# A change to a kernel

A Trainium2 kernel in Tile. Each change is traced through the code before it is run; then its result is given, and at the end why.

## The kernel

This version passes the check below. Parts that the changes do not touch are left out, as marked.

~~~python
from contextlib import ExitStack
import concourse.bass as bass
import concourse.tile as tile
from concourse.ap import dram_disjoint_views
from concourse import mybir
from concourse.masks import make_identity
from concourse._compat import with_exitstack
F32 = mybir.dt.float32
U32 = mybir.dt.uint32
BF16 = mybir.dt.bfloat16
AF = mybir.ActivationFunctionType
ALU = mybir.AluOpType
AX = mybir.AxisListType
PSUM = bass.MemoryType.PSUM
DRAM = bass.MemoryType.DRAM
P = 128
TOPK = 4
PER = P - 3
BIG = float(2**23)
@with_exitstack
def kernel_body(
    ctx: ExitStack,
# ... lines 23 to 36 left out
):
    nc = tc.nc
    N, D = x.shape
    assert D == P
    T = -(-N // P)
    TAIL = N - (T - 1) * P
    KBS = [(k0, min(512, N - k0)) for k0 in range(0, N, 512)]
    NKB = len(KBS)
    GROUPS = [(t, min(t + 4, T)) for t in range(0, T, 4)]
    L0_RES = 5
    TAIL_RES = 6
    def width(t):
        return TAIL if t == T - 1 else P
    def cols(t):
        return slice(t * P, t * P + width(t))
    consts = ctx.enter_context(tc.tile_pool(name="consts", bufs=1))
    keep = ctx.enter_context(tc.tile_pool(name="keep", bufs=1))
    small = ctx.enter_context(tc.tile_pool(name="small", bufs=2))
    lay = ctx.enter_context(tc.tile_pool(name="lay", bufs=1))
    big_open = ExitStack()
    big = big_open.enter_context(tc.tile_pool(name="big", bufs=4))
    dram = ctx.enter_context(tc.tile_pool(name="dram", bufs=1, space=DRAM))
    ps_s = ctx.enter_context(tc.tile_pool(name="ps_s", bufs=2, space=PSUM))
    ps_a = ctx.enter_context(tc.tile_pool(name="ps_a", bufs=1, space=PSUM))
    def pin(ins):
        return tc.keep_in_program_order(ins)
    class Ordered:
        def __init__(self, engine):
            self.engine = engine
        def __getattr__(self, name):
            return lambda *a, **k: pin(getattr(self.engine, name)(*a, **k))
# ... lines 68 to 70 left out
    def chunk(i):
        if i in resident:
            return resident[i]
        if i >= T - pools["n"]:
            c = resident[i] = pools["res"].tile([P, N + 1], F32, name=f"res{i}")
        else:
            c = big.tile([P, N + 1], F32, name="chunk", tag="big")
        pin(nc.sync.dma_start(c[: width(i), :N], adjT[i * P : i * P + width(i), :]))
        if i == T - 1:
            pools["apart"] = True
        return c
    def last_rows():
        pools["apart"] = False
        for g in range(1, 4):
            pin(
                nc.sync.dma_start(
                    resident[T - 1][32 * g : 32 * g + TAIL, :N], adjT[(T - 1) * P :, :]
                )
            )
    def spread(y, queue):
        for g in range(1, 4):
            queue.dma_start(y[32 * g : 32 * g + TAIL, T - 1, :], y[:TAIL, T - 1, :])
    COLS = [(0, 2), (2, 4), (4, 8), (8, 12), (12, 16), (16, 20), (20, T)]
    HELD = 29
    AGAIN = 12
    LAST_ROWS = 16
    BANKWISE = 18
    rows_open = ExitStack()
    l0 = ExitStack()
    kept = l0.enter_context(tc.tile_pool(name="l0_kept", bufs=1))
    first_pass = ExitStack()
    blocks = first_pass.enter_context(tc.tile_pool(name="blocks", bufs=1, side="right"))
    held = blocks.tile([P, HELD, 512], F32, name="held")
    tail = blocks.tile([P, N], F32, name="tail")
    xs = keep.tile([P, T, D], F32, name="xs")
    nc.vector.memset(xs[:, T - 1, :], 0.0)
    def load_x(t0, t1):
        pin(
            nc.sync.dma_start(
                xs[:, t0:t1, :], x[t0 * P : t1 * P, :].rearrange("(t p) f -> p t f", p=P)
            )
        )
# ... lines 113 to 115 left out
    def take(i, b):
        if i < BANKWISE and free_late and not (b == 1 and len(free) > T - 1 - BANKWISE):
            return free_late.pop(0)
        return free.pop(0)
    def give(i, b):
        box, k = places.pop((i, b))
        (free if box is held else free_late).append((box, k))
# ... lines 123 to 126 left out
        runs = []
# ... lines 128 to 135 left out
        for box, k, tiles in runs:
# ... lines 137 to 144 left out
    def load_uppers(c):
        t0, t1 = COLS[c]
        e = t1 * P
        for i in range(t0, min(t1, T - 1)):
            r = slice(i * P, (i + 1) * P)
            if i < LAST_ROWS:
                u = uppers[i] = big.tile([P, N + 1], F32, name="upper", tag="big")
                pin(nc.sync.dma_start(u[:, e:N], adjT[r, e:]))
                if i >= AGAIN:
                    pin(nc.sync.dma_start(u[:, :512], adjT[r, :512]))
                continue
            if i == LAST_ROWS:
                uppers["last"] = big.tile([P, N + 1], F32, name="upper", tag="big")
            o = KBS[-1][1] * (i - LAST_ROWS)
            pin(nc.sync.dma_start(uppers["last"][:, o : o + KBS[-1][1]], adjT[r, KBS[-1][0] :]))
            places[i, 0] = box, k = take(i, 0)
            pin(nc.sync.dma_start(box[:, k, :], adjT[r, :512]))
    def load_tail(g):
        pin(nc.sync.dma_start(tail[32 * g : 32 * g + TAIL, :], adjT[(T - 1) * P :, :]))
    for t0, t1 in ((0, 4), (4, 12), (12, T - 1)):
        load_x(t0, t1)
    pin(nc.sync.dma_start(xs[:TAIL, T - 1, :], x[(T - 1) * P :, :]))
    load_columns(0)
    load_tail(0)
    load_uppers(0)
    load_columns(1)
    ident = consts.tile([P, P], F32, name="ident")
    make_identity(nc, ident)
    ones = consts.tile([P, P], F32, name="ones")
    nc.vector.memset(ones, 1.0)
    ln_eps = consts.tile([P, 1], F32, name="ln_eps")
    nc.vector.memset(ln_eps, 1e-5)
    d2_eps = consts.tile([P, 1], F32, name="d2_eps")
    nc.vector.memset(d2_eps, 1e-10)
    def load_w(name, w):
        t = consts.tile([P, P], F32, name=name)
        nc.gpsimd.dma_start(t, w)
        return t
    def load_b(name, b):
        t = consts.tile([P, P], F32, name=name)
        nc.gpsimd.dma_start(t, bass.AP(tensor=b.tensor, offset=b.offset, ap=[[0, P], [1, P]]))
        return t
    w1, w2 = load_w("w1", l0_w1), load_w("w2", l0_w2)
# ... lines 188 to 191 left out
    a_nat = consts.tile([P, 2], F32, name="a_nat")
    with nc.allow_non_contiguous_dma(reason="256 elements"):
        nc.gpsimd.dma_start(
            a_nat, bass.AP(tensor=l1_a.tensor, offset=l1_a.offset, ap=[[1, P], [P, 2]])
        )
    ident_b = consts.tile([P, P], BF16, name="ident_b")
    nc.vector.tensor_copy(ident_b, ident)
    ones_b = consts.tile([P, P], BF16, name="ones_b")
    nc.vector.memset(ones_b, 1.0)
    node_id = consts.tile([P, T], F32, name="node_id")
    nc.gpsimd.iota(node_id, [[P, T]], base=0, channel_multiplier=1, allow_small_or_imprecise_dtypes=True)
    behind = consts.tile([P, T], F32, name="behind")
    nc.gpsimd.iota(behind[:, : T - 1], [[-P, T - 1]], base=N - P + 1, channel_multiplier=0, allow_small_or_imprecise_dtypes=True)
    nc.vector.memset(behind[:, T - 1 :], 1.0)
    forty = consts.tile([P, 1], F32, name="forty")
    nc.vector.memset(forty, 40.0)
    tri = consts.tile([P, P], BF16, name="tri")
    nc.gpsimd.affine_select(
        out=tri, in_=ones_b, pattern=[[-1, P]], compare_op=ALU.is_ge, fill=0.0, base=0, channel_multiplier=1
    )
    pick = ident[:, 0:2]
    minus_b = consts.tile([P, 32], BF16, name="minus_b")
    nc.vector.memset(minus_b, -1.0)
    order_d = dram.tile([P * T, 2], F32, name="order_d")
    nowhere = consts.tile([P, T, 2], F32, name="nowhere")
    nc.vector.memset(nowhere[:, :, 0:1], 1e6)
    nc.vector.memset(nowhere[:, :, 1:2], -1e5)
    nc.vector.memset(nowhere[0:1, 0, 0:1], 0.0)
    nc.vector.memset(nowhere[0:1, 0, 1:2], 88.0)
    source = consts.tile([P, 2], F32, name="source")
    nc.vector.tensor_scalar(
        source[:, 0:1], ident[:, 2:3], -1.0, 1.0, op0=ALU.mult, op1=ALU.add
    )
    nc.vector.tensor_scalar(source[:, 1:2], source[:, 0:1], -1.0, None, op0=ALU.mult)
    nc.gpsimd.dma_start(order_d.rearrange("(p t) c -> p t c", t=T), nowhere)
    LAST = -(-(N - (T - 1) * PER + 4) // 16) * 16
    HALF = KBS[NKB // 2][0]
    table = dram.tile([P * (T - 1) + LAST, N], F32, name="table")
    knot_at = dram.tile([T * PER, 1], F32, name="knot_at")
    turn = [0]
    def evacuate(dst, src):
        turn[0] ^= 1
        if turn[0]:
            nc.vector.tensor_copy(dst, src)
        else:
            nc.scalar.copy(dst, src)
    def acc(b):
        return ps_a.tile([P, 512], F32, name=f"acc{b}")
    def warm(p, n):
        for _ in range(n):
            pin(
                nc.tensor.matmul(
                    p, ident_b, ident_b[:, None, :].to_broadcast([P, 4, P]), start=True, stop=True
                )
            )
    def span(g):
        return slice(GROUPS[g][0] * P, min(GROUPS[g][1] * P, N))
    def layernorm_relu(dst, g):
        t0, t1 = GROUPS[g]
        n = t1 - t0
        st = small.tile([P, 4, 6], F32, name="ln_st")
        mv = small.tile([P, 4, 2], F32, name="ln_mv")
        rs = small.tile([P, 4], F32, name="ln_rs")
        for t in range(t0, t1):
            nc.vector.bn_stats(st[:, t - t0, :], xs[:, t, :])
            nc.vector.bn_aggr(mv[:, t - t0, :], st[:, t - t0, :])
        root = nc.scalar.activation(rs[:, :n], mv[:, :n, 1], AF.Sqrt, bias=ln_eps)
        nc.vector.reciprocal(rs[:, :n], rs[:, :n])
        nm = small.tile([P, 4], F32, name="ln_nm")
# ... lines 261 to 263 left out
        for t in range(t0, t1):
            o = t - t0
            nc.scalar.activation(
# ... lines 267 to 269 left out
                scale=rs[:, o : o + 1],
                bias=nm[:, o : o + 1],
            )
        return root
    def scale_nodes(dst, src, v, t0, t1):
        nc.vector.tensor_tensor(
            dst[:, t0:t1, :],
            src[:, t0:t1, :],
            v[:, t0:t1, None].to_broadcast([P, t1 - t0, D]),
            ALU.mult,
        )
    def inv_sqrt(name, v):
        r = small.tile([P, T], F32, name=name + "_s")
        nc.scalar.activation(r, v, AF.Sqrt)
        d = keep.tile([P, T], F32, name=name)
        nc.vector.reciprocal(d, r)
        return d
    def transposed(dst, src, g, copy=evacuate):
        t0, t1 = GROUPS[g]
        p = ps_s.tile([P, 512], F32, name="ps")
        for t in range(t0, t1):
            o = (t - t0) * P
            nc.tensor.transpose(
                p[:, o : o + width(t)], src[: width(t), t, :], ident[: width(t), : width(t)]
            )
        copy(dst[:, span(g)], p[:, : span(g).stop - span(g).start])
    def node_product(srcT, w, g, use, behind=False):
        t0, t1 = GROUPS[g]
        p = ps_s.tile([P, 4, P], F32, name="ps")
# ... lines 299 to 309 left out
    def aggregate(y, done, more=None, kept=0, back=1, first=1):
        out = [acc(b) for b in range(NKB)]
        last = T - pools["n"]
        def product(i, b):
            k0, n = KBS[b]
            r = slice(32 * (b % 4), 32 * (b % 4) + TAIL) if i == T - 1 else slice(0, P)
            nc.tensor.matmul(
                out[b][:, :n],
                y[r, i, :],
                chunk(i)[r, k0 : k0 + n],
                start=(i == 0),
                stop=(i == T - 2),
            )
# ... lines 323 to 347 left out
    NG = len(GROUPS)
    degs = keep.tile([P, T], F32, name="degs")
    nc.vector.memset(degs, 1.0)
    h0 = lay.tile([P, T, D], F32, name="h0", tag="Z")
    h0T = lay.tile([P, N], F32, name="h0T", tag="T")
    y1 = lay.tile([P, T, D], F32, name="y1", tag="Y")
    hw2 = lay.tile([P, T, D], F32, name="hw2", tag="H")
# ... lines 355 to 357 left out
    def normed0(g):
        t0, t1 = GROUPS[g]
        n = t1 - t0
        st = small.tile([P, 4, 6], F32, name="ln_st")
        mv = small.tile([P, 4, 2], F32, name="ln_mv")
        rs = small.tile([P, 4], F32, name="ln_rs")
        nm = small.tile([P, 4], F32, name="ln_nm")
# ... lines 365 to 386 left out
    def turned0(g):
        t0, t1 = GROUPS[g]
        p = acc(g % 2)
        for t in range(t0, t1):
            o = (t - t0) * P
            pe.transpose(
                p[:, o : o + width(t)], h0[: width(t), t, :], ident[: width(t), : width(t)]
            )
        return p
    def weighted0(g):
        t0, t1 = GROUPS[g]
        for x_, (dst, w) in enumerate(((y1, w1), (hw2, w2))):
# ... lines 399 to 408 left out
    quarters = consts.tile([P, 1], F32, name="quarters")
# ... lines 410 to 412 left out
    totals = lay.tile([P, N], F32, name="totals", tag="U")
    dinv = keep.tile([P, T], F32, name="dinv")
    root = small.tile([P, T], F32, name="dinv_s")
    sums = {}
    SUMMED = 3
    def ones_sum(c, i):
        if c not in sums:
            sums[c] = ps_s.tile([P, 512], F32, name="ps")
# ... lines 421 to 433 left out
    def finish(c):
        t0, t1 = COLS[c]
        p = ps_s.tile([P, 512], F32, name="ps")
# ... lines 437 to 458 left out
    def add(dst, src):
        dve.tensor_tensor(dst, dst, src, ALU.add)
# ... lines 461 to 473 left out
    def add_columns(c):
        t0, t1 = COLS[c]
        b, o = t0 // 4, P * (t0 % 4)
        e = min(t1 * P, N)
        for i in range(t0, T - 1):
            box, k = places[i, b]
            add(totals[:, t0 * P : e], box[:, k, o : o + e - t0 * P])
    begun = set()
    s1 = []
    def product(i, b, last=False):
        if not s1:
            s1.extend(acc(x_) for x_ in range(NKB))
        k0, n = KBS[b]
# ... lines 487 to 504 left out
        for x_, (lhs, rhs, o) in enumerate(parts_):
# ... lines 506 to 531 left out
    for n_, tag in enumerate("ZT"):
        more = lay.tile([P, 5, 512], F32, name=f"more{n_}", tag=tag)
        free_late.extend((more, k) for k in range(5))
    AHEAD = {0: 2, 1: 2, 2: 3, 3: 4, 4: 4}
# ... lines 536 to 548 left out
        for x_, (i, b) in enumerate(steps):
# ... lines 550 to 570 left out
    for x_, (i, b) in enumerate(steps):
# ... lines 572 to 574 left out
    uT = lay.tile([P, N], F32, name="u1T", tag="U")
    z = lay.tile([P, T, D], F32, name="z", tag="Z")
    zT = lay.tile([P, N], F32, name="zT", tag="T")
    sq = keep.tile([P, T, 1], F32, name="sq")
    parts = [kept.tile([P, 4, 4, 32], BF16, name=f"parts{i}") for i in range(2)]
    for v in parts:
        nc.vector.memset(v, 0.0)
    rest = kept.tile([P, T, 2], F32, name="rest")
    sq_rows = kept.tile([P, N], BF16, name="sq_rows")
    nc.vector.memset(z[:, T - 1, :], 0.0)
    def make_z(t, p):
        w = width(t)
        nc.vector.scalar_tensor_tensor(
            z[:w, t, :], p, dinv[:w, t : t + 1], b1[:w, :], op0=ALU.mult, op1=ALU.add
        )
    def z_natural(g):
        t0, t1 = GROUPS[g]
        p = ps_s.tile([P, 4, P], F32, name="ps")
        for t in range(t0, t1):
            pe.transpose(p[: width(t), t - t0, :], uT[:, cols(t)], ident)
        for t in range(t0, t1):
            make_z(t, p[: width(t), t - t0, :])
        zv = z[:, t0:t1, :]
        nc.vector.scalar_tensor_tensor(zv, zv, 0.1, zv, op0=ALU.mult, op1=ALU.max)
        for t in range(t0, t1):
            junk = small.tile([P, D], F32, name="junk")
            nc.scalar.activation(junk, z[:, t, :], AF.Square, accum_out=sq[:, t, :])
    def z_turned(g):
        t0, t1 = GROUPS[g]
        p = ps_s.tile([P, 512], F32, name="ps")
# ... lines 605 to 614 left out
        def four(v):
            return v.to_broadcast([P, n, 4])
# ... lines 617 to 638 left out
    BANKS = (NKB - 1, *range(NKB - 1))
    for x_ in range(NKB + 3):
# ... lines 641 to 650 left out
    res_rows = rows_open.enter_context(tc.tile_pool(name="rows", bufs=1, side="right"))
    res = l0.enter_context(tc.tile_pool(name="l0_res", bufs=1))
# ... lines 653 to 656 left out
    top_v = res.tile([P, T, 8], F32, name="top_v")
    top_i = res.tile([P, T, 8], U32, name="top_i")
    LATE = T - 5
    strips = []
    nc.vector.memset(top_v[:, T - 1, :], 0.0)
    def strip(t):
        if t in (LATE, T - 2, T - 1):
            i = T - L0_RES + (LATE, T - 2, T - 1).index(t)
            return res_rows.tile([P, N + 1], F32, name=f"strip{t}", tag=f"res{i}")[:, :N]
        if t > LATE:
            return lay.tile([P, N], F32, name=f"strip{t}", tag="UZ"[t - LATE - 1])
        return big.tile([P, N + 1], F32, name="strip", tag="big")[:, :N]
# ... lines 669 to 698 left out
    near_u = res.tile([P, T, TOPK], U32, name="near_u")
    near_t = small.tile([P, T, TOPK], U32, name="near_t")
    def row_numbers(w, t0, t1):
        i, q, u = (v[:w, t0:t1, :TOPK] for v in (top_i, near_t, near_u))
        nc.vector.tensor_scalar(q, i, 7, None, op0=ALU.logical_shift_right)
        nc.vector.tensor_scalar(u, i, 127, None, op0=ALU.bitwise_and)
        nc.vector.scalar_tensor_tensor(u, u, float(T), q, op0=ALU.mult, op1=ALU.add)
    def find_last(t):
        w = width(t)
        pin(nc.vector.max_index(top_i[:w, t, :], top_v[:w, t, :], strips[t][:w, :]))
    sim = res.tile([P, T, TOPK], F32, name="sim")
# ... lines 710 to 714 left out
    pin(nc.vector.tensor_scalar(sim, sim, 0.0, None, op0=ALU.max))
    nc.scalar.activation(sim, sim, AF.Ln, bias=d2_eps)
    nc.scalar.activation(sim, sim, AF.Exp, scale=0.5)
    nc.scalar.activation(sim, sim, AF.Exp, scale=-0.5)
    row_numbers(P, 0, LATE)
    deg2 = small.tile([P, T, 1], F32, name="deg2")
    pin(nc.vector.tensor_reduce(deg2, sim, AX.X, ALU.add))
    deg2s = small.tile([P, T], F32, name="deg2s")
    pin(nc.vector.tensor_tensor(deg2s, deg2[:, :, 0], degs, ALU.add))
    dinv2 = keep.tile([P, T], F32, name="dinv2")
    nc.scalar.activation(deg2s, deg2s, AF.Ln)
    nc.scalar.activation(dinv2, deg2s, AF.Exp, scale=-0.5)
    warm(acc(5), 16)
    y2 = lay.tile([P, T, D], F32, name="y2", tag="Y")
    ydr = dram.tile([P * T, D], F32, name="ydr")
# ... lines 730 to 748 left out
    wgT = consts.tile([P, P], F32, name="wgT")
    wga = consts.tile([P, 2], F32, name="wga")
    rep = consts.tile([P, P], F32, name="rep")
    wrow = consts.tile([P, P], F32, name="wrow")
    p = ps_s.tile([P, 512], F32, name="ps")
    pin(nc.tensor.transpose(p[:, :P], wg, ident))
    nc.vector.tensor_copy(wgT, p[:, :P])
    p = ps_s.tile([P, 512], F32, name="ps")
# ... lines 757 to 765 left out
    simd = res.tile([P, T, TOPK], F32, name="simd")
# ... lines 767 to 769 left out
    near_p = res.tile([P, 1], U32, name="near_p")
    simd_p = res.tile([P, 1], F32, name="simd_p")
# ... lines 772 to 776 left out
    four_w = res.tile([P, 32], F32, name="four_w")
# ... lines 778 to 780 left out
    def gathered(idx):
        g = res.tile([P, D], F32, name="gath", bufs=23)
        nc.gpsimd.indirect_dma_start(
            out=g[: idx.shape[0], :],
            out_offset=None,
            in_=ydr[:, :],
            in_offset=bass.IndirectOffsetOnAxis(ap=idx, axis=0),
        )
        return g
    def last_near():
        g = gathered(near_p)
        dve.tensor_scalar(four_w, four_w, simd_p, None, op0=ALU.mult)
        p = ps_s.tile([P, 512], F32, name="ps")
        pe.matmul(p[:TAIL, :P], four_w[:, :TAIL], g, start=True, stop=True)
        return p
    def add_near(t, engine=nc.vector):
        for k in range(TOPK):
            g = gathered(near_u[:, t, k : k + 1])
            engine.scalar_tensor_tensor(
                xs[:, t, :],
                g,
                simd[:, t, k : k + 1],
                xs[:, t, :],
                op0=ALU.mult,
                op1=ALU.add,
            )
            engine = nc.vector if engine is nc.vector else dve
    def vec(name, n=T, dt=F32):
        return keep.tile([P, n], dt, name=name)
    u2T = lay.tile([P, N], F32, name="u2T", tag="U")
    h1 = lay.tile([P, T, D], F32, name="h1", tag="H")
    hT = lay.tile([P, N], F32, name="h1T", tag="T")
    row_all = lay.tile([P, N], F32, name="row_all", tag="Z")
# ... lines 814 to 816 left out
    def add_l0(t, p):
        w = width(t)
        nc.vector.scalar_tensor_tensor(
            xs[:w, t, :], p, dinv2[:w, t : t + 1], xs[:w, t, :], op0=ALU.mult, op1=ALU.add
        )
    def to_x1(g, s2):
        k0, n = KBS[g]
        nc.scalar.copy(u2T[:, k0 : k0 + n], s2[g][:, :n])
        node_product(u2T, None, g, add_l0)
    own = keep.tile([P, T, P], BF16, name="own", tag="own")
    r_ps = []
    def terms(g):
        t0, t1 = GROUPS[g]
        k0, n = KBS[g]
# ... lines 831 to 833 left out
        p = ps_s.tile([P, 512], F32, name="ps")
# ... lines 835 to 841 left out
    def row_sums(g):
        t0, t1 = GROUPS[g]
        prod = res.tile([P, 4, D], F32, name="prod")
        dve.tensor_tensor(
            prod[:, : t1 - t0, :],
            h1[:, t0:t1, :],
            wrow[:, None, :].to_broadcast([P, t1 - t0, D]),
            ALU.mult,
        )
        return prod
    def natural(g, prod):
        t0, t1 = GROUPS[g]
        e = min(t1, T - 1)
        dve.tensor_reduce(r_nat[:, t0:e], prod[:, : e - t0, :], AX.X, ALU.add)
        if e < t1:
            dve.tensor_reduce(
                r_nat[:TAIL, e:t1], prod[:TAIL, e - t0 : t1 - t0, :], AX.X, ALU.add
            )
    def as_row(g):
        t0, t1 = GROUPS[g]
        k0, n = KBS[g]
        p = ps_s.tile([P, 512], F32, name="ps")
        for t in range(t0, t1):
            w = width(t)
            o = (t - t0) * P
            pe.transpose(
                p[:, o : o + w], r_nat[:w, t : t + 1].to_broadcast([w, P]), ident[:w, :w]
            )
        return act.copy(row_all[:, k0 : k0 + n], p[:, :n])
    c_ps = []
    def column_terms(g):
        if not c_ps:
            c_ps.append(acc(1))
        for t in range(*GROUPS[g]):
            pin(
                nc.tensor.matmul(
                    c_ps[0][: width(t), t : t + 1], hT[:, cols(t)], wga[:, 0:1], start=True, stop=True
                )
            )
    def own_tiles(g):
        t0, t1 = GROUPS[g]
        for c0, c1, w in ((t0, min(t1, T - 1), P), (max(t0, T - 1), t1, TAIL)):
            n = c1 - c0
            if n <= 0:
                continue
            rows_ = row_all[:w, c0 * P : c0 * P + n * w].rearrange("p (t f) -> p t f", f=w)
            mine = r_nat[:w, c0:c1, None].to_broadcast([w, n, w])
            o = own[:w, c0:c1, :w]
            pin(nc.vector.tensor_tensor(o, rows_, mine, ALU.is_equal))
            nc.vector.tensor_tensor(o, o, tri[:w, None, :w].to_broadcast([w, n, w]), ALU.mult)
    late = {0: (15,), 1: (16,), 2: (17,), 3: (18,)}
    complete = []
    def done_l0(g, s2):
        if g >= NG - 2:
            complete.append(s2[g])
            return
        to_x1(g, s2)
        layernorm_relu(h1, g)
        for t in late[g]:
            add_near(t, dve)
        if g:
            terms(g - 1)
        if g == 2:
            own_tiles(0)
# ... lines 906 to 911 left out
        k0, n = KBS[g]
        act.copy(u2T[:, k0 : k0 + n], s2[:, :n])
    for g in (E4, E5):
        p = ps_s.tile([P, 4, P], F32, name="ps")
# ... lines 916 to 918 left out
    def x1(g):
        for t in range(*GROUPS[g]):
            w = width(t)
            dve.scalar_tensor_tensor(
                xs[:w, t, :],
                turned[g - E4][:w, t - GROUPS[g][0], :],
                dinv2[:w, t : t + 1],
                xs[:w, t, :],
                op0=ALU.mult,
                op1=ALU.add,
            )
    stats = {
        g: tuple(
            small.tile([P, 4, *n], F32, name="ln_" + name)
# ... lines 933 to 936 left out
    def moments(t):
        st, mv, _, _ = stats[t // 4]
        dve.bn_stats(st[:, t % 4, :], xs[:, t, :])
        dve.bn_aggr(mv[:, t % 4, :], st[:, t % 4, :])
    def roots(g):
        _, mv, rs, _ = stats[g]
        n = GROUPS[g][1] - GROUPS[g][0]
        act.activation(rs[:, :n], mv[:, :n, 1], AF.Sqrt, bias=ln_eps)
# ... lines 945 to 988 left out
    l1 = ExitStack()
    flags = l1.enter_context(tc.tile_pool(name="l1_flags", bufs=3))
    spare = l1.enter_context(tc.tile_pool(name="l1_spare", bufs=1))
    row_turn = [0]
    def rowtile(name):
        i = row_turn[0]
        row_turn[0] = (i + 1) % L0_RES
        return res_rows.tile([P, N + 1], F32, name=name, tag=f"res{T - L0_RES + i}")
    cnt = (acc(2), acc(3))
    PAD = KBS[-1][1] % 32
    r = 32 * ((NKB - 1) % 4)
    nc.vector.memset(cnt[-1][r : r + 32, KBS[-1][1] : KBS[-1][1] + 32 - PAD], 0.0)
    def node_max(name, v, p):
        hi = small.tile([P, 1], F32, name="hi_n")
        nc.vector.tensor_reduce(hi, v, AX.X, ALU.max)
        nc.tensor.matmul(p, hi.to_broadcast([P, P]), ident, start=True, stop=True)
        top = vec(name, 1)
        nc.vector.tensor_reduce(top, p, AX.X, ALU.max)
        return top
    rmax = node_max("rmax", r_nat, r_ps[0][:, 256:384])
# ... lines 1009 to 1011 left out
    nc.vector.tensor_scalar(r_n, r_nat, rmax, None, op0=ALU.subtract)
    w_n = vec("w_n")
    with tc.issue_after(exps.ins):
        nc.scalar.activation(w_n, r_n, AF.Exp, scale=0.01)
    pay = keep.tile([P, T, 2], F32, name="pay")
# ... lines 1017 to 1021 left out
    seen = lay.tile([P, N], BF16, name="seen", tag="H")
    apart = dram_disjoint_views(order_d[:, :], T)
    tot = [ps_s.tile([P, 512], F32, name="ps") for _ in range(2)]
    QUARTER = N // 4
    SPLIT = QUARTER // 2
    assert N % 4 == 0
    def place(t):
# ... lines 1029 to 1031 left out
        def count(c0, c1, what, mask, start, stop):
            b = c0 // 512
            g = 32 * (b % 4)
            nc.tensor.matmul(
                cnt[b // 4][g : g + 32, c0 - 512 * b : c1 - 512 * b],
                what[:w, :32],
                mask,
                start=start,
                stop=stop,
            )
        mk = flags.tile([P, N], BF16, name="mask")
# ... lines 1043 to 1059 left out
        for b, (k0, n) in enumerate(KBS):
# ... lines 1061 to 1064 left out
    def places_of(b):
# ... lines 1066 to 1068 left out
        mine = spare.tile([P, 4, 32], F32, name="mine", bufs=2)
# ... lines 1070 to 1092 left out
    def total_chunk(t, n):
        if t in resident:
            return resident.pop(t)
        if n < 2 or n > 10:
            tag = "YU"[n % 2]
            c = lay.tile([P, N], F32, name="chunk" + tag, tag=tag)
        elif n < 6:
            c = big.tile([P, N + 1], F32, name="chunk", tag="big")
        else:
            c = rowtile("chunk")
        w = width(t)
        pin(nc.sync.dma_start(c[:w, :N], adjT[t * P : t * P + w, :]))
        return c
    def total(x_):
        t = todo[x_]
        w = width(t)
        c = early.pop(t, None) or total_chunk(t, x_ - len(here))
        for half in range(2):
            for g in range(4):
                k0 = QUARTER * g + SPLIT * half
                n = (SPLIT, QUARTER - SPLIT)[half]
                nc.tensor.matmul(
                    tot[half][32 * g : 32 * g + 32, :n],
                    w_n[:w, t : t + 1].to_broadcast([w, 32]),
                    c[:w, k0 : k0 + n],
                    start=(x_ == 0),
                    stop=(x_ == T - 1),
                )
    early = {todo[len(here) + n]: total_chunk(todo[len(here) + n], n) for n in range(2)}
    def node_terms():
        for g in range(E4 - 1, NG):
            column_terms(g)
        nc.vector.tensor_copy(c_nat[:, : T - 1], c_ps[0][:, : T - 1])
        nc.vector.tensor_copy(c_nat[:TAIL, T - 1 :], c_ps[0][:TAIL, T - 1 : T])
        cmax = node_max("cmax", c_nat, c_ps[0][:, 384:512])
        nc.vector.tensor_scalar(cmx, cmax, rmax, -1.0, op0=ALU.add, op1=ALU.mult)
        c_n = vec("c_n")
        nc.vector.tensor_scalar(c_n, c_nat, rmax, None, op0=ALU.add)
        nc.vector.tensor_scalar(hb, c_n, 0.0, -0.495, op0=ALU.max, op1=ALU.mult)
        nc.scalar.activation(s_n, c_n, AF.Exp, scale=0.99)
        nc.scalar.activation(sig, hb, AF.Exp)
    cmx = vec("cmx", 1)
    s_n, sig, hb = vec("s_n"), vec("sig"), vec("hb")
    done = 0
    for t in range(T):
# ... lines 1138 to 1144 left out
        if 1 <= t <= len(here) + 4 or t in (16, 19):
            total(done)
            done += 1
    for x_ in range(done, T):
        total(x_)
    assert not resident
    sg = lay.tile([P, N], BF16, name="sg", tag="H")
    signs = vec("signs")
    nc.vector.memset(signs[:, T - 1 :], 0.0)
    def signs_of(t):
        w = width(t)
        pin(
            nc.scalar.activation(
                sg[:w, :],
                row_all[:w, :],
                AF.Sign,
                bias=c_nat[:w, t : t + 1],
                accum_out=signs[:w, t : t + 1],
            )
        )
    for t in range(5):
        signs_of(t)
    srtT = keep.tile([T, P, 2], F32, name="srtT")
    nc.vector.memset(srtT[:, :2, 0:1], 1e6)
    nc.vector.memset(srtT[:, :2, 1:2], -1e5)
    for a_, e_, c in ((1, 1 + T * PER, slice(3, P)), (0, T * PER, slice(2, 3))):
        nc.gpsimd.dma_start(
            srtT[:, c, :],
            order_d[a_:e_, :].rearrange("(t f) c -> t f c", f=PER)[:, : c.stop - c.start, :],
        )
    FROM = P - 2
    p = acc(0)
    pin(nc.tensor.transpose(p[:FROM, :T], srtT[:, 2:, 0], ident[:T, :T]))
    pin(nc.tensor.transpose(p[:, T : 2 * T], srtT[:, :, 1], ident[:T, :T]))
    src_u, rs = vec("src_u", dt=U32), vec("rs")
    nc.vector.tensor_copy(src_u[:FROM, :], p[:FROM, :T])
    l1.close()
    moving = {}
    tots = keep.tile([P, QUARTER], F32, name="tots", tag="own")
    def fetch(t):
        m = moving[t] = big.tile([P, N + 1], F32, name="mov", tag="big")
        if t == 0:
            dve.memset(m[0:1, :N], 0.0)
        for c in (slice(0, HALF), slice(HALF, N)) if t == 0 else (slice(0, N),):
            pin(
                nc.gpsimd.indirect_dma_start(
                    out=m[2:, c],
                    out_offset=None,
                    in_=adjT[:, :],
                    in_offset=bass.IndirectOffsetOnAxis(ap=src_u[:FROM, t : t + 1], axis=0),
                    element_offset=c.start,
                    bounds_check=N - 1,
                    oob_is_err=False,
                )
            )
# ... lines 1200 to 1202 left out
    for half in range(2):
        x0 = tots[:, SPLIT * half : (SPLIT, QUARTER)[half]]
        act.copy(x0, tot[half][:, : x0.shape[1]])
        dve.scalar_tensor_tensor(x0, x0, 0.0, x0, op0=ALU.is_equal, op1=ALU.add)
    for g in range(4):
        pin(
            nc.sync.dma_start(
                moving[0][1:2, QUARTER * g : QUARTER * (g + 1)], tots[32 * g : 32 * g + 1, :]
            )
        )
    wk = vec("wk")
    nc.vector.scalar_tensor_tensor(wk, degs, 0.0, w_n, op0=ALU.not_equal, op1=ALU.mult)
    pw, nw, kn = vec("pw"), vec("nw"), vec("kn")
    nc.scalar.activation(pw, rs, AF.Exp)
    nc.scalar.activation(nw, rs, AF.Exp, scale=0.01)
    nc.vector.tensor_scalar(kn, rs, cmx, None, op0=ALU.max)
    nc.scalar.activation(kn, kn, AF.Exp, scale=-0.99)
    dve.tensor_scalar(pw, pw, source[:, 0:1], pick[:, 0:1], op0=ALU.mult, op1=ALU.add)
    dve.tensor_scalar(nw, nw, source[:, 1:2], pick[:, 1:2], op0=ALU.mult, op1=ALU.add)
    wt = lay.tile([P, T, P], F32, name="wt", tag="U")
    nc.vector.tensor_copy(wt[:, :, 0], pw)
    nc.vector.tensor_copy(wt[:, :, 1], nw)
    def weights(g):
        t0, t1 = GROUPS[g]
        p = ps_s.tile([P, 512], F32, name="ps")
        for t in range(t0, t1):
            o = (t - t0) * P
            pe.matmul(
                p[:, o : o + P], kn[:, t : t + 1].to_broadcast([P, P]), ident, start=True, stop=True
            )
        for t in range(t0, t1):
            o = (t - t0) * P
            act.activation(
                wt[:, t, 2:],
                p[:, o + 2 : o + P],
                AF.Relu,
                scale=pw[:, t : t + 1],
                bias=nw[:, t : t + 1],
            )
    weights(0)
    warm(acc(5), 14)
    xw = lay.tile([P, T, D], F32, name="xw", tag="Y")
    def weighted(g):
        t0, t1 = GROUPS[g]
        p = ps_s.tile([P, 4, P], F32, name="ps")
        for t in range(t0, t1):
            pe.matmul(p[: width(t), t - t0, :], hT[:, cols(t)], wg, start=True, stop=True)
        for a_, e_, n in ((t0, min(t1, T - 1), P), (max(t0, T - 1), t1, TAIL)):
            if a_ < e_:
                dve.tensor_copy(xw[:n, a_:e_, :], p[:n, a_ - t0 : e_ - t0, :])
    at_row = keep.tile([T, PER], F32, name="at_row")
    dve.tensor_scalar(at_row, srtT[:, 2 : 2 + PER, 1], cmx[:T, :], None, op0=ALU.max)
    act.activation(at_row, at_row, AF.Exp, scale=-0.99)
    pin(nc.sync.dma_start(knot_at.rearrange("(t f) c -> t (f c)", f=PER), at_row))
    q, ahead_of = vec("q"), vec("ahead_of")
    pair_u, knot_u = vec("pair_u", dt=U32), vec("knot_u", dt=U32)
    around = keep.tile([P, T, 2], F32, name="around")
    dve.memset(around, 1.0)
    def row_places(t0, t1):
        q_, a_ = q[:, t0:t1], ahead_of[:, t0:t1]
        dve.tensor_scalar(q_, signs[:, t0:t1], 0.5, N / 2 - 0.25, op0=ALU.mult, op1=ALU.add)
        dve.tensor_scalar(q_, q_, BIG, None, op0=ALU.add)
        dve.tensor_scalar(q_, q_, -BIG, None, op0=ALU.add)
        dve.tensor_copy(knot_u[:, t0:t1], q_)
        dve.tensor_scalar(a_, q_, PER // 2 + 1.0, 1.0 / PER, op0=ALU.add, op1=ALU.mult)
        dve.tensor_scalar(a_, a_, BIG, None, op0=ALU.add)
        dve.tensor_scalar(a_, a_, -BIG, None, op0=ALU.add)
        dve.scalar_tensor_tensor(q_, a_, 3.0, q_, op0=ALU.mult, op1=ALU.add)
        dve.tensor_scalar(pair_u[:, t0:t1], q_, -1.0, None, op0=ALU.add)
    def knots_around(t):
        w = width(t)
        pin(
            nc.gpsimd.indirect_dma_start(
                out=around[:w, t, :],
                out_offset=None,
                in_=knot_at[:, :],
                in_offset=bass.IndirectOffsetOnAxis(ap=knot_u[:w, t : t + 1], axis=0),
            )
        )
    def make_knots(t):
        m = moving.pop(t)
        o = rowtile("knots")
        p = [acc(b) for b in range(NKB)]
        for b, (k0, n) in enumerate(KBS):
            pe.matmul(p[b][:, :n], wt[:, t, :], m[:, k0 : k0 + n], start=True, stop=True)
        for b, (k0, n) in enumerate(KBS):
            (dve.tensor_copy if b % 2 else act.copy)(o[:, k0 : k0 + n], p[b][:, :n])
            if t < T - 1:
                dve.tensor_copy(moving[t + 1][:2, k0 : k0 + n], o[:2, k0 : k0 + n])
        n = P if t < T - 1 else LAST
        for c in (slice(0, HALF), slice(HALF, N)) if t in (0, T - 2, T - 1) else (slice(0, N),):
            pin(nc.sync.dma_start(table[t * P : t * P + n, c], o[:n, c]))
    BATCHES = {3: (0, 8), 11: (8, 16), 17: (16, T)}
    near = []
    for t in range(T):
        if t + 3 < T:
            fetch(t + 3)
        for _ in range(min(len(near), 3)):
            knots_around(near.pop(0))
        make_knots(t)
# ... lines 1303 to 1308 left out
            weights(t // 4 + 1)
        if t % 3 == 2 and t // 3 < NG:
            weighted(t // 3)
        if t == T - 4:
            dve.tensor_scalar(row_all, row_all, rmax, 0.99, op0=ALU.subtract, op1=ALU.mult)
            act.activation(row_all, row_all, AF.Exp, bias=forty)
    assert not near
    inv_s, hb40 = vec("inv_s"), vec("hb40")
    act.activation(inv_s, hb, AF.Exp, scale=2.0, bias=forty)
    dve.tensor_scalar(hb40, hb, -1.0, -40.0, op0=ALU.mult, op1=ALU.add)
    kap, sca, gap = vec("kap"), vec("sca"), vec("gap")
    dve.tensor_tensor(gap, around[:, :, 1], around[:, :, 0], ALU.subtract)
    dve.tensor_scalar(gap, gap, 1e-37, None, op0=ALU.max)
    dve.reciprocal(gap, gap)
    dve.tensor_tensor(sca, s_n, around[:, :, 0], ALU.subtract)
    dve.tensor_tensor(sca, sca, gap, ALU.mult)
    dve.tensor_scalar(sca, sca, 1e-25, 1.0, op0=ALU.max, op1=ALU.min)
    dve.reciprocal(kap, sca)
    dve.tensor_scalar(kap, kap, -1.0, None, op0=ALU.add)
    dve.tensor_tensor(sca, sca, sig, ALU.mult)
    rows_open.close()
    big_open.close()
    big = ctx.enter_context(tc.tile_pool(name="big", bufs=5))
    between = ExitStack()
    pairs = between.enter_context(tc.tile_pool(name="pairs", bufs=3, side="right"))
    pools.clear()
    pools.update(n=TAIL_RES)
    py = [acc(b) for b in range(NKB)]
    rows, attention = {}, {}
    def gather(t):
        w = width(t)
        r = rows[t] = pairs.tile([P, 2, N], F32, name="pair", tag="pair")
        pin(
            nc.gpsimd.indirect_dma_start(
                out=r[:w].rearrange("p a n -> p (a n)"),
                out_offset=None,
                in_=table[:, :],
                in_offset=bass.IndirectOffsetOnAxis(ap=pair_u[:w, t : t + 1], axis=0),
            )
        )
    ORDER = [T - 1, *range(T - 1)]
    def cuts(t):
        if t == T - 2:
            return [slice(0, 1024), slice(1024, 2048), slice(2048, N)]
        return [slice(0, N)]
    def divided(t):
        w = width(t)
        r = rows.pop(t)
        at = attention[t] = big.tile([P, N + 1], F32, name="att", tag="big")
        for c in cuts(t):
            dve.scalar_tensor_tensor(
                at[:w, c], r[:w, 0, c], kap[:w, t : t + 1], r[:w, 1, c], op0=ALU.mult, op1=ALU.add
            )
    def inverted(t):
        w = width(t)
        at = attention[t]
        for c in cuts(t):
            act.activation(at[:w, c], at[:w, c], AF.Ln, scale=sca[:w, t : t + 1])
            act.activation(at[:w, c], at[:w, c], AF.Exp, scale=-1.0, bias=hb40[:w, t : t + 1])
    def weighed(t):
        w = width(t)
        at = attention.pop(t)
        for c in cuts(t):
            dve.scalar_tensor_tensor(
                at[:w, c],
                row_all[:w, c],
                inv_s[:w, t : t + 1],
                at[:w, c],
                op0=ALU.max,
                op1=ALU.mult,
            )
        for b, (k0, n) in enumerate(KBS):
            pe.matmul(
                py[b][:, :n],
                xw[:w, t, :],
                at[:w, k0 : k0 + n],
                start=(t == ORDER[0]),
                stop=(t == ORDER[-1]),
            )
    for t in ORDER[:3]:
        gather(t)
    for x_, t in enumerate(ORDER):
        divided(t)
        if x_ + 3 < T:
            gather(ORDER[x_ + 3])
        inverted(t)
        if x_:
            weighed(ORDER[x_ - 1])
    for i in range(3):
        resident[i] = chunk(i)
    weighed(ORDER[-1])
    between.close()
    tl = ctx.enter_context(ExitStack())
    pools.update(res=tl.enter_context(tc.tile_pool(name="t_res", bufs=1)))
    yT = lay.tile([P, N], F32, name="yT", tag="U")
    attended = lay.tile([P, T, D], F32, name="attended", tag="Y")
    for b, (k0, n) in enumerate(KBS):
        evacuate(yT[:, k0 : k0 + n], py[b][:, :n])
    def attend(t, p):
        w = width(t)
        nc.vector.tensor_scalar(attended[:w, t, :], p, wk[:w, t : t + 1], None, op0=ALU.mult)
        if t == T - 1:
            spread(attended, nc.gpsimd)
    def ahead(step, lead):
        def more(i):
            if i == 0:
                for g in range(min(lead + 1, NG)):
                    step(g)
            elif i % 4 == 0 and i // 4 + lead < NG:
                step(i // 4 + lead)
        return more
    rdeg = keep.tile([P, T], F32, name="rdeg")
    nc.vector.tensor_scalar(rdeg, degs, 1.0, None, op0=ALU.max)
    nc.vector.reciprocal(rdeg, rdeg)
    u3T = lay.tile([P, N], F32, name="u3T", tag="U")
    h2 = lay.tile([P, T, D], F32, name="h2", tag="H")
    h2T = lay.tile([P, N], F32, name="h2T", tag="T")
    def add_x(t, p):
        w = width(t)
        nc.vector.tensor_tensor(xs[:w, t, :], p, xs[:w, t, :], ALU.add)
    def to_h2(g, s3):
        k0, n = KBS[g]
        evacuate(u3T[:, k0 : k0 + n], s3[g][:, :n])
        node_product(u3T, None, g, add_x)
        layernorm_relu(h2, g)
        if g == NG - 1:
            spread(h2, nc.gpsimd)
# ... lines 1436 to 1438 left out
    def own(i):
        if i % 2 == 0 and 4 <= i < 4 + 2 * NG:
            g = (i - 4) // 2
            transposed(h2T, h2, g)
            node_product(h2T, ws, g, add_x)
    u4T = lay.tile([P, N], F32, name="u4T", tag="U")
    h3 = lay.tile([P, T, D], F32, name="h3", tag="Y")
    def add_l2(t, p):
        w = width(t)
        nc.vector.scalar_tensor_tensor(
            xs[:w, t, :], p, rdeg[:w, t : t + 1], xs[:w, t, :], op0=ALU.mult, op1=ALU.add
        )
    def to_h3(g, s4):
        k0, n = KBS[g]
        evacuate(u4T[:, k0 : k0 + n], s4[g][:, :n])
        node_product(u4T, wn, g, add_l2)
        layernorm_relu(h3, g)
        if g == NG - 1:
            spread(h3, nc.gpsimd)
    aggregate(h2, to_h3, own)
    u5T = lay.tile([P, N], F32, name="u5T", tag="Z")
    def add_l3(t, p):
        w = width(t)
        r = small.tile([P, D], F32, name="l3")
        nc.vector.tensor_tensor(r[:w, :], p, b3[:w, :], ALU.add)
        nc.vector.scalar_tensor_tensor(
            xs[:w, t, :], r[:w, :], 0.0, xs[:w, t, :], op0=ALU.max, op1=ALU.add
        )
        if t == T - 1:
            nc.sync.dma_start(out[t * P :, :], xs[:w, t, :])
        if t % 4 == 3 or t == T - 2:
            t0 = t - t % 4
            nc.sync.dma_start(
                out[t0 * P : (t + 1) * P, :].rearrange("(t p) f -> p t f", p=P),
                xs[:, t0 : t + 1, :],
            )
    def to_out(g, s5):
        k0, n = KBS[g]
        evacuate(u5T[:, k0 : k0 + n], s5[g][:, :n])
        node_product(u5T, w3, g, add_l3)
    aggregate(h3, to_out)
_INS = [
# ... lines 1481 to 1493 left out
def kernel(**inputs):
# ... lines 1495 to 1501 left out
    for name in _INS:
# ... lines 1503 to 1505 left out
        args.append(
            nc.dram_tensor(
# ... lines 1508 to 1510 left out
    o = nc.dram_tensor(
# ... lines 1512 to 1518 left out
~~~

## The check

Each version is built for the chip and then run in the instruction-level simulator with its race detector on. The run must end, and the outputs must be finite and agree with the reference within bounds. A version can fail by a data race, a semaphore race, a deadlock, NaN or inf, wrong values, a read of memory that it has not written, or a refusal by the build. The simulator fills memory that was never written with NaN and refuses most reads of bytes that still belong to an earlier tile. Tile gives a tile its slot at its first write; tiles of one tag take their slots in the order in which the code first writes them, while other ready work may be reordered; a deadlock over slots is found when the kernel is built.

## Change 1, to the kernel above

~~~diff
--- before.py
+++ after.py
@@ -218,6 +218,9 @@
     nc.vector.memset(nowhere[:, :, 1:2], -1e5)
     nc.vector.memset(nowhere[0:1, 0, 0:1], 0.0)
     nc.vector.memset(nowhere[0:1, 0, 1:2], 88.0)
+    below = consts.tile([P, P], F32, name="below")
+    nc.vector.memset(below, 1.0)
+    nc.vector.memset(below[:, 0:1], 0.0)
     source = consts.tile([P, 2], F32, name="source")
     nc.vector.tensor_scalar(
         source[:, 0:1], ident[:, 2:3], -1.0, 1.0, op0=ALU.mult, op1=ALU.add
@@ -1172,26 +1175,25 @@
             srtT[:, c, :],
             order_d[a_:e_, :].rearrange("(t f) c -> t f c", f=PER)[:, : c.stop - c.start, :],
         )
-    FROM = P - 2
     p = acc(0)
-    pin(nc.tensor.transpose(p[:FROM, :T], srtT[:, 2:, 0], ident[:T, :T]))
+    pin(nc.tensor.transpose(p[:, :T], srtT[:, :, 0], ident[:T, :T]))
     pin(nc.tensor.transpose(p[:, T : 2 * T], srtT[:, :, 1], ident[:T, :T]))
     src_u, rs = vec("src_u", dt=U32), vec("rs")
-    nc.vector.tensor_copy(src_u[:FROM, :], p[:FROM, :T])
+    nc.vector.tensor_copy(src_u, p[:, :T])
     l1.close()
     moving = {}
     tots = keep.tile([P, QUARTER], F32, name="tots", tag="own")
     def fetch(t):
         m = moving[t] = big.tile([P, N + 1], F32, name="mov", tag="big")
         if t == 0:
-            dve.memset(m[0:1, :N], 0.0)
+            dve.memset(m[0:2, :N], 0.0)
         for c in (slice(0, HALF), slice(HALF, N)) if t == 0 else (slice(0, N),):
             pin(
                 nc.gpsimd.indirect_dma_start(
-                    out=m[2:, c],
+                    out=m[:, c],
                     out_offset=None,
                     in_=adjT[:, :],
-                    in_offset=bass.IndirectOffsetOnAxis(ap=src_u[:FROM, t : t + 1], axis=0),
+                    in_offset=bass.IndirectOffsetOnAxis(ap=src_u[:, t : t + 1], axis=0),
                     element_offset=c.start,
                     bounds_check=N - 1,
                     oob_is_err=False,
@@ -1204,12 +1206,6 @@
         x0 = tots[:, SPLIT * half : (SPLIT, QUARTER)[half]]
         act.copy(x0, tot[half][:, : x0.shape[1]])
         dve.scalar_tensor_tensor(x0, x0, 0.0, x0, op0=ALU.is_equal, op1=ALU.add)
-    for g in range(4):
-        pin(
-            nc.sync.dma_start(
-                moving[0][1:2, QUARTER * g : QUARTER * (g + 1)], tots[32 * g : 32 * g + 1, :]
-            )
-        )
     wk = vec("wk")
     nc.vector.scalar_tensor_tensor(wk, degs, 0.0, w_n, op0=ALU.not_equal, op1=ALU.mult)
     pw, nw, kn = vec("pw"), vec("nw"), vec("kn")
@@ -1283,8 +1279,20 @@
         m = moving.pop(t)
         o = rowtile("knots")
         p = [acc(b) for b in range(NKB)]
+        if t == 0:
+            for b, (k0, n) in enumerate(KBS):
+                for g in range(4):
+                    a_, e_ = max(k0, QUARTER * g), min(k0 + n, QUARTER * (g + 1))
+                    if a_ < e_:
+                        pe.matmul(
+                            p[b][:, a_ - k0 : e_ - k0],
+                            below[32 * g : 32 * g + 1, :],
+                            tots[32 * g : 32 * g + 1, a_ - QUARTER * g : e_ - QUARTER * g],
+                            start=(a_ == k0),
+                            stop=False,
+                        )
         for b, (k0, n) in enumerate(KBS):
-            pe.matmul(p[b][:, :n], wt[:, t, :], m[:, k0 : k0 + n], start=True, stop=True)
+            pe.matmul(p[b][:, :n], wt[:, t, :], m[:, k0 : k0 + n], start=(t > 0), stop=True)
         for b, (k0, n) in enumerate(KBS):
             (dve.tensor_copy if b % 2 else act.copy)(o[:, k0 : k0 + n], p[b][:, :n])
             if t < T - 1:
@@ -1309,9 +1317,6 @@
             weights(t // 4 + 1)
         if t % 3 == 2 and t // 3 < NG:
             weighted(t // 3)
-        if t == T - 4:
-            dve.tensor_scalar(row_all, row_all, rmax, 0.99, op0=ALU.subtract, op1=ALU.mult)
-            act.activation(row_all, row_all, AF.Exp, bias=forty)
     assert not near
     inv_s, hb40 = vec("inv_s"), vec("hb40")
     act.activation(inv_s, hb, AF.Exp, scale=2.0, bias=forty)
@@ -1326,6 +1331,8 @@
     dve.reciprocal(kap, sca)
     dve.tensor_scalar(kap, kap, -1.0, None, op0=ALU.add)
     dve.tensor_tensor(sca, sca, sig, ALU.mult)
+    dve.tensor_scalar(row_all, row_all, rmax, 0.99, op0=ALU.subtract, op1=ALU.mult)
+    act.activation(row_all, row_all, AF.Exp, bias=forty)
     rows_open.close()
     big_open.close()
     big = ctx.enter_context(tc.tile_pool(name="big", bufs=5))
@@ -1346,7 +1353,7 @@
                 in_offset=bass.IndirectOffsetOnAxis(ap=pair_u[:w, t : t + 1], axis=0),
             )
         )
-    ORDER = [T - 1, *range(T - 1)]
+    ORDER = [0, T - 1, *range(1, T - 1)]
     def cuts(t):
         if t == T - 2:
             return [slice(0, 1024), slice(1024, 2048), slice(2048, N)]
@@ -1365,18 +1372,20 @@
         for c in cuts(t):
             act.activation(at[:w, c], at[:w, c], AF.Ln, scale=sca[:w, t : t + 1])
             act.activation(at[:w, c], at[:w, c], AF.Exp, scale=-1.0, bias=hb40[:w, t : t + 1])
-    def weighed(t):
-        w = width(t)
-        at = attention.pop(t)
+    def limited(t):
+        w = width(t)
         for c in cuts(t):
             dve.scalar_tensor_tensor(
-                at[:w, c],
+                attention[t][:w, c],
                 row_all[:w, c],
                 inv_s[:w, t : t + 1],
-                at[:w, c],
+                attention[t][:w, c],
                 op0=ALU.max,
                 op1=ALU.mult,
             )
+    def weighed(t):
+        w = width(t)
+        at = attention.pop(t)
         for b, (k0, n) in enumerate(KBS):
             pe.matmul(
                 py[b][:, :n],
@@ -1388,14 +1397,19 @@
     for t in ORDER[:3]:
         gather(t)
     for x_, t in enumerate(ORDER):
+        if x_ == T - 1:
+            limited(ORDER[x_ - 1])
         divided(t)
         if x_ + 3 < T:
             gather(ORDER[x_ + 3])
         inverted(t)
+        if 0 < x_ < T - 1:
+            limited(ORDER[x_ - 1])
         if x_:
             weighed(ORDER[x_ - 1])
     for i in range(3):
         resident[i] = chunk(i)
+    limited(ORDER[-1])
     weighed(ORDER[-1])
     between.close()
     tl = ctx.enter_context(ExitStack())
~~~

### Trace

1. The hunks, in order.
- H1: new `below` [128,128] fp32 in `consts`, ones except column 0.
- H2: `FROM` removed; the transpose into `acc(0)` takes `srtT[:, :, 0]`; `src_u` has 128 rows; `fetch` memsets `m[0:2]` for t = 0 and gathers into `m[:, c]` (tag "big").
- H3: the four DMAs `tots` → `moving[0][1:2]` removed.
- H4: for t = 0, K=1 matmuls `below` × `tots` into `acc0..acc5`; the main matmul has `start=(t > 0)`.
- H5, H6: the `row_all` rescale moves behind the knots loop.
- H7: `ORDER = [0, T-1, 1, ...]`.
- H8, H9: `limited` split from `weighed`, calls reordered.

2. Sizes. `late`, `E4`, `E5` and `acc(5)` point to NKB = 6, so N lies between 2561 and 3072, with TAIL ≤ 32 and N % 4 == 0. The input shapes are not printed. N = 2708 fits (T = 22, TAIL = 20, QUARTER = 677) and serves as the worked case. KBS starts: 0, 512, 1024, 1536, 2048, 2560.

3. H2, indices. `srtT[:, :2, 0:1]` is memset to 1e6, columns 2.. come from the DMAs. After the transpose, `src_u` rows 0 and 1 hold 1000000 and rows 2.. hold what rows 0..125 held before. Gather row p lands in `m[p]`, so rows 2..127 get the same data. Rows 0 and 1 exceed `bounds_check=N - 1` with `oob_is_err=False`. Are such rows skipped or filled? The Trainium skill does not say. For t = 0 either a skip after `dve.memset(m[0:2, :N], 0.0)` or a zero fill leaves zeros. The memset covers both rows that the removed DMA and the old memset covered.

4. H2, rows 0 and 1 for t ≥ 1. They are written by `dve.tensor_copy(moving[t + 1][:2, ...], o[:2, ...])` in `make_knots(t)`. The gather for t+1 is traced earlier (`fetch(t + 3)`), and its output now names those rows. Tile tracks this write-after-write, so the copy follows the gather and the carry survives. The gather waits on nothing from `make_knots(t)`, so no cycle forms.

5. H3. The removed DMAs carried the waits on `tots`. The new matmuls read `tots` directly, a tracked read after `act.copy` and the `dve.scalar_tensor_tensor`. All 128 partitions of `tots` are written, since `tot[half][32*g : 32*g+32]` covers g = 0..3.

6. H4, values. Old contribution of row 1: `wt[1, 0, j] * tots`. From `source`, partition 1 gives pw = exp(rs)·1 + 0 and nw = −exp(0.01·rs) + 1. `srtT[:, 1, 1]` is −1e5, so both exponentials vanish: pw = 0, nw = 1. Then `wt[1,t,0] = 0`, `wt[1,t,1] = 1`, `wt[1,t,2:] = relu(0 + 1) = 1`. That is exactly a row of `below`. The algebra agrees.

7. H4, written-bits. Pieces for N = 2708:
- b0: g0 [0,512) start.
- b1: g0 [512,677) start; g1 [677,1024).
- b2: g1 [1024,1354) start; g2 [1354,1536).
- b3: g2 [1536,2031) start; g3 [2031,2048).
- b4: g3 [2048,2560) start. b5: g3 [2560,2708) start.
Each bank's first piece has `a_ == k0`, M = 128, so it clears the bits on all four quadrants; the second piece has disjoint columns and overwrites; the main matmul with `start=False` then adds onto set bits everywhere. If issued without overlap the sums are right.

8. H4, operands. `below[32g:32g+1, :]` and `tots[32g:32g+1, ...]` both start at partition 0, 32, 64 or 96, in SBUF, fp32. The start partitions agree, and `aggregate.product` already slices at `32 * (b % 4)`. Output widths ≤ 512 stay inside a bank. Odd starting columns (165 in b1) are 4-byte aligned fp32. Nothing here is illegal.

9. H4, neighbours on TensorE. Each seed matmul has K = 1, and its row tile follows from its start partition. In b1 the piece from partition 0 (row tile 0) is directly followed by the piece from partition 32 (row tile 1), both writing tile `p[1]`, one bank, all four quadrants, columns 0..164 and 165..511. The same holds in b2 (row tiles 1, 2) and b3 (row tiles 2, 3). Does anything keep them apart? The columns are disjoint, so there is no data dependency. `pe` pins program order only, which is queue order. The Trainium skill, "TensorE: Matmul & The Clock Gate", states that matmuls in distinct row groups run concurrently, starting a few nanoseconds apart. The Trainium skill, "PSUM — Partial Sum Buffer", states that different row tiles may not access one bank at once, that software must synchronise them, and that such writes raise the collision error from four fp32 columns up. The widths here are 165 and 347, 330 and 182, 495 and 17. Tile gives two TensorE writes into one bank of one tile queue order only, which does not suffice across row tiles of one tiling mode.

10. How the other row-tiled matmuls differ. `product` pairs row tile `b % 4` with its own tile `out[b]`, so different row tiles hit different banks. `total` and `count` use column tiles: their operands all start at partition 0, so they stay in one row tile. The new loop has neither separation: no printed line puts a wait between g and g+1 in one bank. The conflict exists for any N in range, because QUARTER boundaries fall off multiples of 512 unless N is 2048 or 4096-like; for 2708 three banks are hit.

11. H5, H6. `row_all` raw is read by `signs_of`, whose later calls sit in left-out loop lines; moving the rescale later only puts it after all of them. Its reader `limited` is traced afterwards. Tag "Z" of `lay` is untouched until `u5T`.

12. H7 to H9. x_=0: divided(0), gather(ORDER[3]), inverted(0). x_=1: divided(21), inverted(21), limited(0), weighed(0) with start, w = 128. x_=2: limited(21), weighed(21) on `xw[:20]`, accumulating. x_=21: limited(19), divided(20), inverted(20), weighed(19); then limited(20), weighed(20) with stop, `ORDER[-1] = T-2`. Every tile is limited once, after inversion and before its matmul. Tag "big" has 5 slots: two attention tiles in the loop, then attention[20] plus three chunks. `pairs` holds 3, each freed by `divided`. The K = 20 matmul of tile 21 now sits between full-array matmuls; it writes the same columns as its neighbours in each bank, five banks apart in issue, and uses row tile 0 within the full array, a weaker concern than step 9.

13. Space. `below` adds 512 bytes per partition; the total cannot be formed from the printed lines.

14. Weighing. Values, written-bits, initialisation and slots close. The fault that stays open is step 9: back-to-back matmuls from different row tiles into the same PSUM bank in `make_knots(0)`, with queue order only, present on every schedule since the order is pinned. A build refusal for this same pattern or for space is possible but rests on unseen behaviour. The forecast is a failure by PSUM bank conflict, counted as a data race.

Verdict before the run: it fails with a data race (chance of passing: 36 in 100).

### Result

The version failed with a data race.

~~~text
PsumBankConflict: PSUM bank conflict (core 0): PE WRITE(acc1_3259) and the earlier PE WRITE(acc1_3259) both use PSUM bank 3, partitions 0-31, and nothing orders them: the earlier instruction is PE instruction #1453 and engine PE is only synchronized with PE instructions through #1419. PSUM collision: two Tensor Engine matmuls from different row tiles (stationary operands at SBUF partitions 0 and 32, tiling mode 32x128) write the same PSUM bank quadrant (partitions 0-127 and 0-127) without ordering. The PE array runs different row tiles of one tiling mode concurrently; on trn2 this is NRT error 1004 (PSUM_COLLISION) at 4 or more fp32 columns per matmul and silently wrong sums at 1-2 columns.
Prior Instruction I-3265 :  PE Matmult out=[dt.float32@acc1_3259_set:[[512, 128], [1, 165]]] in=[dt.float32@tots_3182_set+512:[[677, 1], [1, 165]], dt.float32@below_160_set:[[128, 1], [1, 128]]] start_tensor_calc=True stop_tensor_calc=False tile_size=(32, 128) tile_position=(0, 0) 
Current Instruction I-3266 :  PE Matmult out=[dt.float32@acc1_3259_set+165:[[512, 128], [1, 347]]] in=[dt.float32@tots_3182_set+21664:[[677, 1], [1, 347]], dt.float32@below_160_set+4096:[[128, 1], [1, 128]]] start_tensor_calc=False stop_tensor_calc=False tile_size=(32, 128) tile_position=(32, 0) 
~~~

## Trying a fix

Step 9 found this fault. Instructions I-3265 and I-3266 are the 165- and 347-column seeds in `acc1_3259`, row tiles (0, 0) and (32, 0). The repair must give all seeds the full-array row tile. Four masked K=128 weights do so, and they fit beside `tots` in the slot of `own`.

~~~diff
--- before.py
+++ after.py
@@ -219,7 +219,4 @@
     nc.vector.memset(nowhere[0:1, 0, 0:1], 0.0)
     nc.vector.memset(nowhere[0:1, 0, 1:2], 88.0)
-    below = consts.tile([P, P], F32, name="below")
-    nc.vector.memset(below, 1.0)
-    nc.vector.memset(below[:, 0:1], 0.0)
     source = consts.tile([P, 2], F32, name="source")
     nc.vector.tensor_scalar(
@@ -1183,5 +1180,5 @@
     l1.close()
     moving = {}
-    tots = keep.tile([P, QUARTER], F32, name="tots", tag="own")
+    tots = keep.tile([P, QUARTER + 4 * P], F32, name="tots", tag="own")
     def fetch(t):
         m = moving[t] = big.tile([P, N + 1], F32, name="mov", tag="big")
@@ -1207,4 +1204,9 @@
         act.copy(x0, tot[half][:, : x0.shape[1]])
         dve.scalar_tensor_tensor(x0, x0, 0.0, x0, op0=ALU.is_equal, op1=ALU.add)
+    dve.memset(tots[:, QUARTER:], 0.0)
+    for g in range(4):
+        dve.memset(
+            tots[32 * g : 32 * g + 1, QUARTER + P * g + 1 : QUARTER + P * (g + 1)], 1.0
+        )
     wk = vec("wk")
     nc.vector.scalar_tensor_tensor(wk, degs, 0.0, w_n, op0=ALU.not_equal, op1=ALU.mult)
@@ -1287,6 +1289,6 @@
                         pe.matmul(
                             p[b][:, a_ - k0 : e_ - k0],
-                            below[32 * g : 32 * g + 1, :],
-                            tots[32 * g : 32 * g + 1, a_ - QUARTER * g : e_ - QUARTER * g],
+                            tots[:, QUARTER + P * g : QUARTER + P * (g + 1)],
+                            tots[:, a_ - QUARTER * g : e_ - QUARTER * g],
                             start=(a_ == k0),
                             stop=False,
~~~

Every seed now has K=128, so no two row tiles meet in a bank. Each weight block is one only on partition 32g and columns 1 to 127; all rows of `tots` are written, so the masked rows add zero. For N = 2708 the enlarged tile takes 4756 bytes against 5632 for `own`, and `consts` gets 512 bytes back. The risks left are the out-of-bounds gather rows and the reordered attention loop, which the first fault may have hidden. Chance of passing: 80 in 100.

The patched version passed the check.

The run confirms that the seeds no longer conflict and that the wider `tots` fits; the patched version was not run on a chip. The patch cures the fault: every seed has `tile_position` row 0 by its full 128 partitions. "The repair must give all seeds the full-array row tile" is too strong: a wait between the seeds would also order them. It gives up the one-partition operands, and `below` as a tile of its own.

## Why change 1 failed

The rule stands in the message and in the Trainium skill, "PSUM — Partial Sum Buffer": different row tiles of one tiling mode run concurrently and may not write one bank quadrant unsynchronised, even on disjoint columns. Before the change, the sums entered `moving[0][1:2]` by DMA and reached each bank inside one 128-partition matmul, so no second row tile wrote it.

The trace in hindsight. Step 9 decided it, on the piece table of step 7, and both hold; the message confirms step 2's assumed size through 677, 165 and 347. The same pairing in `acc2` and `acc3` was not reported: the check stopped at `acc1`.

Resting on left-out lines: step 4 (first `fetch` calls), step 6 (the write of `rs`), step 9 (what `pe` is), step 11 (later `signs_of` calls).

The build accepted the pattern and the space, closing step 14's doubt. The patched version keeps the out-of-range rows of step 3 and the K = 20 matmul of step 12, so neither faults in the simulator; on a chip, not run.

To carry over. When a change adds matmuls whose operands are short partition slices starting at 0, 32, 64 or 96, list each one's row tile, tiling mode and PSUM bank: neighbours from different row tiles of one tiling mode writing one bank quadrant collide even on disjoint columns, and program order does not separate them.
